# A change to a kernel

A Trainium2 kernel in raw Bass. Each change is traced through the code before it is run; then its result is given, and at the end why.

## The inputs

From the reference program:

~~~python
kernel_name = 'mk_gnn_preln_d4_gnn_r16_18b6f2'
~~~

The reference program's inputs, by name, type and shape:

~~~text
x: float32 [3125, 128]
src: int32 [100000]
dst: int32 [100000]
edge_attr_16: float32 [100000, 16]
edge_type_8: int32 [100000]
edge_weight: float32 [100000]
L0_gnn_W: float32 [128, 128]
L0_gnn_att_src: float32 [8, 16]
L0_gnn_att_dst: float32 [8, 16]
L0_gnn_bias: float32 [128]
L0_gnn_gamma: float32 [128]
L0_gnn_beta: float32 [128]
L1_gnn_comp1: float32 [8, 8]
L1_gnn_V1: float32 [8, 128, 128]
L1_gnn_bias1: float32 [128]
L1_gnn_comp2: float32 [8, 8]
L1_gnn_V2: float32 [8, 128, 128]
L1_gnn_bias2: float32 [128]
L2_gnn_Wq: float32 [128, 512]
L2_gnn_bq: float32 [512]
L2_gnn_Wk: float32 [128, 512]
L2_gnn_bk: float32 [512]
L2_gnn_Wv: float32 [128, 512]
L2_gnn_bv: float32 [512]
L2_gnn_Wskip: float32 [128, 128]
L2_gnn_bskip: float32 [128]
L2_gnn_Wbeta: float32 [384]
L2_gnn_gn_weight: float32 [128]
L2_gnn_gn_bias: float32 [128]
L2_gnn_gn_mean_scale: float32 [128]
L3_gnn_ee_w1: float32 [16, 128]
L3_gnn_ee_b1: float32 [128]
L3_gnn_ee_g1: float32 [128]
L3_gnn_ee_bb1: float32 [128]
L3_gnn_ee_w2: float32 [128, 128]
L3_gnn_ee_b2: float32 [128]
L3_gnn_mlp_w1: float32 [128, 128]
L3_gnn_mlp_b1: float32 [128]
L3_gnn_mlp_g1: float32 [128]
L3_gnn_mlp_bb1: float32 [128]
L3_gnn_mlp_w2: float32 [128, 128]
L3_gnn_mlp_b2: float32 [128]
L3_gnn_mlp_g2: float32 [128]
L3_gnn_mlp_bb2: float32 [128]
~~~

## The kernel

This version passes the check below. Parts that the changes do not touch are left out, as marked.

~~~python
from contextlib import ExitStack
import concourse.bass as bass
from concourse import mybir
F32 = mybir.dt.float32
I32 = mybir.dt.int32
ALU = mybir.AluOpType
ACT = mybir.ActivationFunctionType
AX_X = mybir.AxisListType.X
P = 128
N = 3125
E = 100000
D = 128
NT = -(-N // P)
NLAST = N - (NT - 1) * P
NP = NT * P
# ... lines 16 to 18 left out
K = 2 * SS
# ... lines 20 to 22 left out
assert ST + NT - 1 <= SS and SS == 4 * JB and SETS % NQ == 0
# ... lines 24 to 32 left out
PR = PC * PB
assert NB + TN - 1 <= PR and PR % 4 == 0
FAR, FLOOR = 2.0 ** 60, 2.0 ** 58
NW = NT * D
ARENA = 30720
def build(nc, t, out):
    ctx = ExitStack()
    with ctx:
# ... lines 41 to 43 left out
        def sem(name):
            stage_sems.append(nc.alloc_semaphore(name=name))
            return stage_sems[-1]
# ... lines 47 to 52 left out
        X = sb("X", [P, NW])
        H = sb("H", [P, NW])
        HT = sb("HT", [P, NP])
# ... lines 56 to 65 left out
        att = sb("att", [P, K * 8])
# ... lines 67 to 72 left out
        A = sb("arena", [P, ARENA])
        PS = ctx.enter_context(nc.psum_tensor("PS", [P, 4096], F32))
# ... lines 75 to 98 left out
        def bc_mid(ap, n):
            return ap.unsqueeze(1).to_broadcast([ap.shape[0], n, ap.shape[1]])
        def bcast_load(eng, dst, src):
            return eng.dma_start(dst, src.partition_broadcast(P))
        def load_tiles(eng, row, at, top):
            _, values = nc.values_load_multi_w_load_instructions(row[0:1, bass.ds(at, 4)], engines=[eng], min_val=0, max_val=top,
# ... lines 105 to 118 left out
        def stage_norm(name, table=False, then=None):
            s_cen, s_sq, s_var, s_std, s_h, s_t = (sem(name + x) for x in ("_cen", "_sq", "_var", "_std", "_h", "_t"))
            s_e, s_o, s_te = sem(name + "_e"), sem(name + "_o"), sem(name + "_te")
# ... lines 122 to 124 left out
            with nc.Block() as block:
                if table:
                    @block.sync
                    def _(sp):
                        sp.dma_start(es, edge_sum).then_inc(s_e, 16)
                        rows = tab_h.rearrange("(t p) f -> p t f", p=P)
                        for g, (a, b) in enumerate(GROUPS):
                            sp.wait_ge(s_h, g + 1)
                            sp.dma_start(rows[:, a:b, :], v3(H[:, a * D:b * D])).then_inc(s_o, 16)
                        sp.wait_ge(s_o, 112)
# ... lines 135 to 142 left out
                def _(dve):
                    ch = Chain(name + "_c", dve)
                    ch(dve.tensor_reduce(mu, v3(X[:]), AX_X, ALU.add))
# ... lines 146 to 149 left out
                    for g, (a, b) in enumerate(GROUPS):
                        dve.wait_ge(s_sq, g + 1)
                        ins = dve.tensor_reduce(var[:, a:b], v3(sq[:, a * D:b * D]), AX_X, ALU.add)
# ... lines 153 to 168 left out
                def _(act):
# ... lines 170 to 176 left out
                    if not table:
                        for g, (a, b) in enumerate(GROUPS):
                            act.wait_ge(s_t, g + 1)
                            nc.scalar.copy(HT[:, a * P:b * P], PS[:, a * P:b * P]).then_inc(s_te, 1)
# ... lines 181 to 211 left out
        def stage_begin():
# ... lines 213 to 241 left out
            assert o + 2 * NW <= 30464
            ad = A[:, 30464:30464 + NT * 8]
            with nc.Block() as block:
# ... lines 245 to 273 left out
                def _(pool):
# ... lines 275 to 292 left out
                    nc.gpsimd.tensor_tensor(v3(dsts), tab[:, :, 0:D], bc_mid(adb, NT), ALU.mult).then_inc(s_ad, 1)
                @block.scalar
                def _(act):
# ... lines 296 to 300 left out
                    for g, (a, b) in enumerate(GROUPS):
                        act.wait_ge(s_t, g + 1)
                        nc.scalar.copy(HT[:, a * P:b * P], PS[:, a * P:b * P]).then_inc(s_te, 1)
                    for g, (a, b) in enumerate(GROUPS):
                        act.wait_ge(s_mm, g + 1)
                        nc.scalar.copy(tab[:, a:b, 0:D], v3(PS[:, a * D:b * D])).then_inc(s_ev, 1)
                @block.vector
                def _(dve):
# ... lines 309 to 334 left out
                    ch(dve.tensor_reduce(mu, v3(X[:]), AX_X, ALU.add))
# ... lines 336 to 339 left out
                    for g, (a, b) in enumerate(GROUPS):
                        dve.wait_ge(s_sq, g + 1)
                        ins = dve.tensor_reduce(lvar[:, a:b], v3(sq[:, a * D:b * D]), AX_X, ALU.add)
# ... lines 343 to 361 left out
                    ch(dve.tensor_tensor(v3(srcs), tab[:, :, 0:D], bc_mid(asb, NT), ALU.mult))
                    dve.tensor_reduce(tab[:, :, D:D + 8], srcs.rearrange("p (t h c) -> p t h c", t=NT, c=16), AX_X,
# ... lines 364 to 371 left out
                    ch(dve.tensor_reduce(ad.rearrange("p (t h) -> p t h", h=8),
                                         dsts.rearrange("p (t h c) -> p t h c", t=NT, c=16), AX_X, ALU.add))
                @block.tensor
                def _(pe):
# ... lines 376 to 380 left out
                    project_tiles(pe, HT, w, s_mm, s_te)
# ... lines 382 to 392 left out
        def gather_sets(pool, name, table, idx, G, width, idx_now, full, frees):
# ... lines 394 to 397 left out
            def two_rounds(i, last):
                for r in range(2):
                    for q in range(NQ):
                        for f, per in frees:
# ... lines 402 to 405 left out
                            pool.sem_inc(s_dummy, 1)
# ... lines 407 to 409 left out
                        if q == 0:
                            pool.wait_ge(s_ix, i * 2 + r + 1)
                            pool.sem_inc(s_dummy, 1)
# ... lines 413 to 419 left out
            assert rounds % 2 == 0
# ... lines 421 to 423 left out
        def each_set(eng, step, between=()):
            at = 0
            for part in tuple(between) + (None,):
                with eng.Fori(at, at + 2 if part else SETS // NQ - 1) as i:
                    for q in range(NQ):
                        step(i, q, i * NQ + q, NQ)
                if part:
                    part()
                    at += 2
# ... lines 433 to 435 left out
        def after(i, q, n=1):
            return i + (q + n) // NQ, (q + n) % NQ, i * NQ + (q + n)
        def stage_aggregate(name, acc, chunks, heads=0, spill=None, width=D, table=None, idx=None,
                            edge_w=None):
            W = sum(chunks)
            o = acc[1]
            ACC = A[:, acc[0]:acc[0] + NT * W]
# ... lines 443 to 446 left out
            Y = [A[:, o + 8 * W * i:o + 8 * W * (i + 1)] for i in range(2)] if heads or edge_w is not None else None
            o += 16 * W if Y else 0
# ... lines 449 to 453 left out
            assert o + 128 <= ARENA, (name, o)
            RG = 4 if len(chunks) == 2 or edge_w is not None else 8
# ... lines 456 to 464 left out
            with nc.Block() as block:
# ... lines 466 to 485 left out
                if heads:
                    @block.gpsimd
                    def _(pool):
                        pool.sem_inc(y_done, CR)
                        with pool.Fori(0, SETS // NQ) as i:
                            for q in range(NQ):
# ... lines 492 to 494 left out
                                y3 = Y[q % 2].rearrange("p (k f) -> p k f", f=W)
                                g3 = G[:, q * 8 * width:(q + 1) * 8 * width].rearrange("p (k f) -> p k f", f=width)
                                p3 = att[:, bass.ds(s * (8 * heads), 8 * heads)].rearrange("p (k h) -> p k h", h=heads)
# ... lines 498 to 516 left out
                def _(act):
                    if heads == 4:
                        act.sem_inc(ya_done, CR)
                        with act.Fori(0, SETS // NQ) as i:
                            for q in range(NQ):
# ... lines 522 to 524 left out
                                act.sem_inc(s_dd, 1)
                                y3 = Y[q % 2].rearrange("p (k f) -> p k f", f=W)
                                for k in range(8):
                                    for h in (2, 3):
                                        o = 258 + (h - 2) * D
                                        ins = nc.scalar.activation(
                                            y3[:, k, o:o + D], G[:, (q * 8 + k) * width:(q * 8 + k) * width + D],
                                            ACT.Copy, scale=att[:, bass.ds(s * 32 + (k * 4 + h), 1)])
                                ins.then_inc(ya_done, 1)
                    if edge_w is not None:
                        act.sem_inc(r_done, CR)
                        with act.Fori(0, SETS // NQ) as i:
                            for q in range(NQ):
# ... lines 538 to 540 left out
                                act.sem_inc(s_dd, 1)
                                y3 = Y[q % 2].rearrange("p (k f) -> p k f", f=W)
# ... lines 543 to 553 left out
                def _(pe):
                    pe.sem_inc(sum_done, CR)
                    if edge_w is not None:
                        pe.sem_inc(z_done, CR)
# ... lines 558 to 565 left out
                    def step(i, q, s, more):
# ... lines 567 to 577 left out
                        for u in range(4):
                            ss = s * 4 + u
                            pe.wait_ge(add_done, ss * 2 + (2 - 2 * RG + CR))
                            for c, wc in enumerate(chunks):
                                b, at = region(q * 4 + u, c), sum(chunks[:c])
                                for g in range(2):
                                    k = 2 * u + g
                                    rhs = (Y[q % 2][:, k * W + at:k * W + at + wc] if Y else
# ... lines 586 to 594 left out
                def _(dve):
                    ch = Chain(name + "_c0", dve)
                    ch(dve.memset(ACC, 0.0))
                    if edge_w is not None:
                        ch(dve.memset(GE[0:32, :], 1.0))
                        for y in Y:
                            ch(dve.memset(y.rearrange("p (k f) -> p k f", f=W)[:, :, 2 * D:2 * D + 1], 1.0))
                        dve.sem_inc(s_ones, 1)
                    dve.sem_inc(add_done, CR)
                    def prepare(i, q, s, load=lambda: None):
                        dve.wait_ge(sum_done, s * 4 + (4 - 8 + CR))
                        if heads:
                            nc.vector.tensor_tensor(v3(M[q % 2]), bc_mid(iota_row[:], 8),
# ... lines 608 to 620 left out
                    def add_up(q, s, tiles):
                        for u, n in enumerate(tiles):
                            ss = s * 4 + u
                            dve.wait_ge(sum_done, ss + 1 + CR)
                            if heads == 8:
                                dve.wait_ge(add_done, ss * 2 + CR)
                                a = ACC[:, bass.ds(n * W, W)]
                                b = region(q * 4 + u, 0)
                                nc.vector.tensor_tensor(a, a, PS[:, b:b + W], ALU.add).then_inc(add_done, 2)
                                continue
                            for v in range(2):
                                dve.wait_ge(add_done, ss * 2 + (v - 1 + CR))
                                lo, hi = ((0, W // 2), (W // 2, W))[v]
                                b = region(q * 4 + u, v if lead == 2 else 0) + (0 if lead == 2 else lo)
                                a = ACC[:, bass.ds(n * W + lo, hi - lo)]
# ... lines 636 to 647 left out
        def stage_gat(ad, aside):
            LAG, RG = 8, 12
            CH = SETS // 4
            RS, W = 6, 136
# ... lines 652 to 657 left out
            ACC = A[:, o + 6144:o + 6144 + NT * W]
            o += 6144 + NT * W
            assert o <= 24576
            Y = [att[:, 1088 * i:1088 * (i + 1)].rearrange("p (k h c) -> p k h c", k=8, h=8) for i in range(2)]
            E = [HT[:, 2560 + 256 * i:2816 + 256 * i] for i in range(2)]
            EX = [att[:, 2560 + 256 * i:2816 + 256 * i] for i in range(2)]
            XS, SC, DX = (att[:, 3072 + 256 * i:3328 + 256 * i] for i in range(3))
            RST = att[:, 3840:4097]
            KEY = [att[:, 4104 + 128 * i:4232 + 128 * i] for i in range(2)]
            FM, LM = att[:, 4360:4488], att[:, 4488:4616]
            pq, f8 = att[:, 4616:4620], att[:, 4624:4632]
            e1 = [att[:, 4640 + 64 * i:4704 + 64 * i] for i in range(2)]
            o = 4768
            T33, L33, R33 = (att[0:2, o + 136 * i:o + 136 * i + 132] for i in range(3))
            o += 408
            F32_, LB, RB, PV, QV = (att[0:2, o + 128 * i:o + 128 * (i + 1)] for i in range(5))
            o += 640
            OH, BD = att[0:2, o:o + 128], att[0:2, o + 128:o + 136]
            mx, dd, fx = (att[0:2, o + 136 + 4 * i:o + 140 + 4 * i] for i in range(3))
            delta = att[0:2, o + 148:o + 150]
            r0 = att[0:2, o + 152:o + 152 + CH]
            assert o + 200 <= 6656
            kf, kl, cont = (HT[0:2, K * i:K * (i + 1)] for i in range(3))
# ... lines 681 to 695 left out
            with nc.Block() as block:
# ... lines 697 to 735 left out
                def _(act):
                    def onehots(s):
# ... lines 738 to 740 left out
                        nc.scalar.activation(MT[s % 2], DB[s % 2], ACT.Abs, bias=pidx[:, 0:1], scale=-1.0
                                             ).then_inc(s_ab, 1)
                        act.wait_ge(s_ab, s + 1)
                        nc.scalar.activation(MT[s % 2], MT[s % 2], ACT.Relu, bias=ones[:, 0:1], scale=-1.0
                                             ).then_inc(mt_done, 1)
                    def copy_weights(s):
# ... lines 747 to 750 left out
                        nc.scalar.copy(Y[s % 2][:, :, :, 16], w).then_inc(copy_done, 1)
                    onehots(0)
                    for s in range(SETS + LAG):
# ... lines 754 to 758 left out
                        if b == 0:
# ... lines 760 to 762 left out
                            nc.scalar.copy(XS, B7[:, 128:384]).then_inc(x_done, 1)
# ... lines 764 to 773 left out
                def _(dve):
# ... lines 775 to 796 left out
                    def masks(c):
# ... lines 798 to 800 left out
                        ch(dve.tensor_tensor(r, bc_mid(k[:, 1:P], 2), bc_mid(k[:, 0:P - 1], 2), ALU.not_equal))
# ... lines 802 to 804 left out
                        dve.sem_inc(mask_done, 1)
# ... lines 806 to 810 left out
                    def chain(c):
# ... lines 812 to 815 left out
                        dve.tensor_copy(l3[:, :, 1:33], bc_mid(link[:, sl], 4))
                        dve.tensor_copy(b3, bc_mid(back[:, sl], 4))
# ... lines 818 to 821 left out
                        dve.sem_inc(r_done, 1)
                        dve.tensor_tensor_scan(R33, L33, T33, -BIG, ALU.add, ALU.max)
                        ch(dve.tensor_tensor_scan(RB[:, ::-1], LB[:, ::-1], F32_[:, ::-1], -BIG, ALU.add, ALU.max))
                        ch(dve.tensor_tensor(p3, r3[:, :, 0:32], bc_mid(cont[:, sl], 4), ALU.add))
                        dve.tensor_tensor(q3[:, :, 0:31], rb3[:, :, 1:32], bc_mid(cont[:, 32 * c + 1:32 * c + 32], 4),
# ... lines 827 to 830 left out
                        dve.scalar_tensor_tensor(BD.rearrange("p (g h) -> p g h", g=2), bc_mid(fx, 2), -1.0,
                                                 bc_in(delta, 4), ALU.add, ALU.mult).then_inc(pq_ready, 1)
                    def maxima(c):
# ... lines 834 to 836 left out
                        dve.sem_inc(p_done, 1)
# ... lines 838 to 845 left out
                    def rescale(c):
                        n = dve.value_load(ntile[0:1, 16 * c:16 * c + 1], min_val=0, max_val=NT - 1)
                        a = ACC[:, bass.ds(n * W, W)].rearrange("p (h c) -> p h c", c=17)
                        dve.wait_ge(add_done, 16 * c + 1)
                        ch(dve.scalar_tensor_tensor(a, bc_in(f8, 17), 1.0, a, ALU.add, ALU.mult))
                    def add_up(s):
# ... lines 852 to 854 left out
                        for u, n in enumerate(tiles):
# ... lines 856 to 858 left out
                            a, b = ACC[:, bass.ds(n * W, W)], (ss % RS) * 512
                            dve.tensor_tensor(a, a, PS[:, b:b + W], ALU.add).then_inc(add_done, 1)
# ... lines 861 to 906 left out
                def _(pe):
# ... lines 908 to 947 left out
                    def sums(s, half):
                        for u in range(2 * half, 2 * half + 2):
# ... lines 950 to 953 left out
                            for g in range(2):
                                k = 2 * u + g
                                ins = nc.tensor.matmul(PS[:, b:b + W], M[s % 2][:, k * P:(k + 1) * P],
# ... lines 957 to 973 left out
        def stage_sum(name, table, rel, aside=None, plan=None):
            RG, RM, GROUPS_N = 16, 4, -(-ST // 4)
            G = A[:, 0:RG * 1024]
            M = [att[:, 1024 * i:1024 * (i + 1)] for i in range(RM)]
            src, typ = HT[:, 0:2 * ST].bitcast(I32), HT[:, 2 * ST:4 * ST].bitcast(I32)
            pos = HT[0:1, 2368:2368 + SS].bitcast(I32)
# ... lines 980 to 983 left out
            with nc.Block() as block:
# ... lines 985 to 1012 left out
                def _(dve):
# ... lines 1014 to 1019 left out
                    else:
                        dve.wait_ge(s_ix, 16)
                        dve.sem_inc(s_rows, 1)
# ... lines 1023 to 1041 left out
                def _(pe):
# ... lines 1043 to 1047 left out
                    for s in range(SETS):
# ... lines 1049 to 1051 left out
                        at = load_tiles(mybir.EngineType.PE, pos, s * 4, 4 * RG - 1)
# ... lines 1053 to 1055 left out
                        for u, (n, e) in enumerate(zip(tiles, at)):
# ... lines 1057 to 1064 left out
        def bn_vector(dve, ch, Z, gamma, beta, v, mean_scale=None, by_group=None):
# ... lines 1066 to 1071 left out
            for a, b in GROUPS:
                dve.tensor_tensor(v3(Z[:, a * D:b * D]), v3(Z[:, a * D:b * D]), bc_mid(mean, b - a), ALU.subtract
# ... lines 1074 to 1080 left out
            ch(dve.tensor_tensor(v3(Z), v3(Z), bc_mid(std, NT), ALU.mult))
            if by_group is None:
                ch(dve.tensor_tensor(v3(Z), v3(Z), bc_mid(beta, NT), ALU.add))
                return
            for a, b in GROUPS:
                z = v3(Z[:, a * D:b * D])
                dve.tensor_tensor(z, z, bc_mid(beta, b - a), ALU.add).then_inc(by_group, 1)
# ... lines 1088 to 1100 left out
        def stage_gat_end(ACC):
# ... lines 1102 to 1107 left out
            bias, gam, bet, mean, var, std = (A[:, o + D * i:o + D * (i + 1)] for i in range(6))
            with nc.Block() as block:
                @block.sync
                def _(sp):
                    bcast_load(sp, bias, t["L0_gnn_bias"]).then_inc(s_w, 16)
# ... lines 1113 to 1115 left out
                def _(dve):
# ... lines 1117 to 1124 left out
                    for a, b in GROUPS:
                        z = v3(Z[:, a * D:b * D])
                        dve.tensor_tensor(z, z, bc_mid(bias, b - a), ALU.add).then_inc(bn[0], 1)
# ... lines 1128 to 1137 left out
        class RelTable:
# ... lines 1139 to 1171 left out
            def scalar(self, act):
                for a in range(NT):
# ... lines 1174 to 1177 left out
                    nc.scalar.copy(self.tb[a % 4][:, 512:1024], PS[:, b:b + 512]).then_inc(self.s_ea, 1)
            def tensor(self, pe, s_te):
                pe.wait_ge(self.s_w, 16)
                for a in range(NT):
# ... lines 1182 to 1186 left out
                    for c in range(2):
                        b = (a % 4) * 1024 + 512 * c
                        ins = nc.tensor.matmul(PS[:, b:b + 512], HT[:, a * P:(a + 1) * P],
                                               self.wr[:, 512 * c:512 * (c + 1)], start=True, stop=True)
                    ins.then_inc(self.s_mm, 1)
        def stage_rel_end(name, bias_ap, then):
            s_w, s_h, s_t, s_te = (sem(name + x) for x in ("_w", "_h", "_t", "_te"))
            bias = A[:, ARENA - D:ARENA]
            with nc.Block() as block:
                @block.sync
                def _(sp):
                    bcast_load(sp, bias, bias_ap).then_inc(s_w, 16)
# ... lines 1199 to 1203 left out
                def _(dve):
                    ch = Chain(name + "_c", dve)
                    dve.wait_ge(s_w, 16)
                    ch(dve.tensor_tensor(v3(H[:]), v3(PS[:, 0:NW]), bc_mid(bias, NT), ALU.add))
# ... lines 1208 to 1215 left out
                def _(act):
                    for g in range(7):
                        a, b = 512 * g, min(512 * g + 512, NP)
                        act.wait_ge(s_t, g + 1)
                        nc.scalar.copy(HT[:, a:b], PS[:, a:b]).then_inc(s_te, 1)
                    then.scalar(act)
        def stage_edge_sum(name, ACC, bias_ap, base):
            s_w, s_b, s_t, s_te, s_mm, s_me, s_o = (
# ... lines 1224 to 1227 left out
            w2, b2, bias = (A[:, o + D * i:o + D * (i + 1)] for i in range(3))
            assert o + 3 * D <= ARENA
            with nc.Block() as block:
                @block.sync
                def _(sp):
                    sp.dma_start(w2, t["L3_gnn_ee_w2"]).then_inc(s_w, 16)
                    bcast_load(sp, b2, t["L3_gnn_ee_b2"]).then_inc(s_w, 16)
                    bcast_load(sp, bias, bias_ap).then_inc(s_w, 16)
                    sp.wait_ge(s_me, 7)
                    sp.dma_start(edge_sum, S).then_inc(s_o, 16)
                    sp.wait_ge(s_o, 16)
# ... lines 1239 to 1260 left out
                def _(act):
                    for g, (lo, hi) in enumerate(GROUPS):
                        act.wait_ge(s_t, g + 1)
                        b = (g % 4) * 512
                        nc.scalar.copy(FT[:, lo * P:hi * P], PS[:, b:b + (hi - lo) * P]).then_inc(s_te, 1)
                @block.vector
                def _(dve):
                    ch = Chain(name + "_c", dve)
                    dve.wait_ge(s_w, 48)
                    dve.tensor_tensor(v3(S), bc_in(a3[:, :, 2 * D], D), bc_mid(b2, NT), ALU.mult).then_inc(s_b, 1)
                    ch(dve.tensor_tensor(v3(X[:]), a3[:, :, 0:D], v3(X[:]), ALU.add))
                    ch(dve.tensor_tensor(v3(X[:]), v3(X[:]), bc_mid(bias, NT), ALU.add))
# ... lines 1273 to 1278 left out
        class Queries:
            def __init__(self):
# ... lines 1281 to 1291 left out
                assert o + 528 <= 23000
                self.crow = A[0:4, 26500:26500 + NP]
                self.src = att[0:PB, 0:PC * P]
# ... lines 1295 to 1350 left out
            def scalar_first(self, act):
# ... lines 1352 to 1358 left out
                for half in range(2):
                    act.wait_ge(self.s_b7, 3 + half)
                    nc.scalar.copy(idx_pair[:, 4 * PB * half:4 * PB * (half + 1)], PS[:, o:o + 4 * PB]
                                   ).then_inc(self.s_b7e, 1)
            def tensor(self, pe, s_te):
                pe.wait_ge(self.s_b7e, 4)
                for g in range(7):
                    n = self.width(g)
                    x = HT[:, 512 * g:512 * g + n]
# ... lines 1368 to 1384 left out
            def scalar(self, act):
                for g in range(7):
                    if g >= 4:
                        act.wait_ge(self.s_uo[g % 4], 16)
                    for h in (0, 2):
                        act.wait_ge(self.s_u, 4 * g + h + 1)
                        o, src = self.move(g, h)
                        nc.scalar.activation(o, src, ACT.Identity, bias=self.b[:, h:h + 1]).then_inc(self.s_ua, 1)
                    act.wait_ge(self.s_c, g + 1)
                    n = self.width(g)
                    nc.scalar.activation(self.crow[:, 512 * g:512 * g + n], PS[0:4, 3584:3584 + n], ACT.Identity,
                                         bias=self.beta).then_inc(self.s_ce, 1)
# ... lines 1397 to 1405 left out
        def stage_attention():
            NG, RG, RU, W = PR // 4, 12, 6, 129
            ACC = A[:, 0:TN4 * W]
            o = TN4 * W
            G = A[:, o:o + RG * 4 * W]
            o += RG * 4 * W
# ... lines 1412 to 1418 left out
            T = [A[:, o + 4 * W * i:o + 4 * W * (i + 1)].rearrange("p (u e) -> p u e", e=W) for i in range(2)]
            o += 8 * W
            nf, hot = att[:, 4096:4096 + PR], att[0:TN, 5120:5120 + PR]
            assert o <= ARENA
            reset, cp = att[:, 0:2 * PR], att[:, 2 * PR:3 * PR]
            r2 = reset.rearrange("p (j v) -> p j v", v=2)
            o = 3 * PR
            rm = [att[:, o + 8 * i:o + 8 * (i + 1)] for i in range(4)]
            rr = [att[:, o + 32 + 8 * i:o + 40 + 8 * i] for i in range(4)]
            dd = [att[:, o + 64 + 4 * i:o + 68 + 4 * i] for i in range(4)]
            ff = [att[:, o + 80 + 4 * i:o + 84 + 4 * i] for i in range(8)]
            ct = att[0:TN, o + 128:o + 256]
            ni = att[:, o + 256:o + 257].bitcast(I32)
            nb = att[:, o + 257:o + 258]
# ... lines 1433 to 1440 left out
            with nc.Block() as block:
# ... lines 1442 to 1460 left out
                def _(pool):
                    for g in range(NG):
                        if g >= RG:
                            pool.wait_ge(sum_done, 2 * (g - RG + 1))
                        for u in range(4):
                            o = ((g % RG) * 4 + u) * W
# ... lines 1467 to 1471 left out
                def _(pe):
# ... lines 1473 to 1478 left out
                    def turn(g):
# ... lines 1480 to 1482 left out
                        for u in range(4):
                            o, b = ((g % RG) * 4 + u) * W, (g % 2) * 512 + u * P
# ... lines 1485 to 1504 left out
                    def sums(g):
# ... lines 1506 to 1509 left out
                        for v in range(2):
                            if g:
                                pe.wait_ge(acc_done, 4 * (g - 1) + 2 * v + 2)
                            for u in (2 * v, 2 * v + 1):
                                o, b = ((g % RG) * 4 + u) * W, 3072 + 512 * v + (u % 2) * W
                                ins = nc.tensor.matmul(PS[:, b:b + W], PB_[g % 2][:, u * P:(u + 1) * P], G[:, o:o + W],
# ... lines 1516 to 1527 left out
                def _(act):
                    def move_turned(g):
# ... lines 1530 to 1532 left out
                        nc.scalar.copy(XT[g % 2], PS[:, (g % 2) * 512:(g % 2) * 512 + 512]).then_inc(xt_done, 1)
                    def mask(g):
# ... lines 1535 to 1537 left out
                        nc.scalar.activation(MK[g % 3], DB[g % 3], ACT.Abs, bias=nb, scale=FAR).then_inc(mask_done, 1)
                    def move_back(g):
# ... lines 1540 to 1543 left out
                        nc.scalar.copy(PB_[g % 2], PS[:, b:b + 512]).then_inc(pb_done, 1)
                    def weights(g):
# ... lines 1546 to 1548 left out
                        for u in range(4):
                            ins = nc.scalar.activation(PT[g % 2][:, u * P:(u + 1) * P], T[g % 2][:, u, 0:P], ACT.Exp,
                                                       bias=rr[g % 4][:, 2 * u + 1:2 * u + 2], scale=-1.0)
# ... lines 1552 to 1567 left out
                def _(dve):
                    ch = Chain("a_c", dve)
                    dve.memset(G.rearrange("p (k f) -> p k f", f=W)[:, :, D:W], 1.0).then_inc(s_one, 1)
# ... lines 1571 to 1574 left out
                    for i in range(2):
                        dve.memset(T[i][:, :, P:W], FLOOR)
# ... lines 1577 to 1589 left out
                    dve.sem_inc(s_cpe, 1)
# ... lines 1591 to 1602 left out
                    def maxima(g):
# ... lines 1604 to 1606 left out
                        m = rm[g % 4].rearrange("p (u v) -> p u v", v=2)[:, :, 1]
                        ch(dve.tensor_reduce(m, T[g % 2], AX_X, ALU.min))
                        before = rr[(g - 1) % 4][:, 7:8] if g else 0.0
                        ch(dve.tensor_tensor_scan(rr[g % 4], reset[:, 8 * g:8 * g + 8], rm[g % 4], before, ALU.add,
                                                  ALU.min))
                        r = rr[g % 4].rearrange("p (u v) -> p u v", v=2)
                        dve.tensor_tensor(dd[g % 4], r[:, :, 0], r[:, :, 1], ALU.subtract).then_inc(d_done, 1)
                    def add_up(g, u, n):
                        if u == 0:
                            dve.wait_ge(f_done, g + 1)
                        if u % 2 == 0:
                            dve.wait_ge(sum_done, 2 * g + u // 2 + 1)
                        if g or u:
                            dve.wait_ge(acc_done, 4 * g + u)
                        a = ACC[:, bass.ds(n * W, W)]
                        b = 3072 + 512 * (u // 2) + (u % 2) * W
                        dve.scalar_tensor_tensor(a, a, ff[g % 8][:, u:u + 1], PS[:, b:b + W], ALU.mult, ALU.add
                                                 ).then_inc(acc_done, 1)
                    for i in range(1, NG + 3):
                        if i >= 3:
                            tiles = load_tiles(mybir.EngineType.DVE, npair, 4 * (i - 3), TN - 1)
                            for u in range(4):
                                add_up(i - 3, u, tiles[u])
                        if i <= NG:
                            for u in range(4):
                                logits(i - 1, u)
# ... lines 1633 to 1648 stand in the diff
            rd, ra = A[:, o:o + 100], A[:, o + 100:o + 200]
# ... lines 1650 to 1664 stand in the diff
                    bcast_load(sp, gw, t["L2_gnn_gn_weight"]).then_inc(s_w, 16)
                    bcast_load(sp, gb, t["L2_gnn_gn_bias"]).then_inc(s_w, 16)
                    bcast_load(sp, gm, t["L2_gnn_gn_mean_scale"]).then_inc(s_w, 16)
                    sp.wait_ge(s_ae, 1)
                    sp.dma_start(a_rows, aR).then_inc(s_ar, 16)
                    sp.wait_ge(s_ar, 16)
                    sp.dma_start(aT.rearrange("h (t n) -> h t n", n=TW), a_rows.rearrange("t (h n) -> h t n", h=4)
                                 ).then_inc(s_ar, 16)
                @block.tensor
                def _(pe):
# ... lines 1675 to 1680 stand in the diff
                            if a >= 2:
                                pe.wait_ge(s_ze, a - 1)
                            for u in range(4):
                                b = (a % 2) * 512 + u * P
                                ins = nc.tensor.transpose(PS[:, b:b + P], a4[:, 4 * a + u, 0:D], ident[:])
                            ins.then_inc(s_zt, 1)
                        if a > 0:
                            c = a - 1
# ... lines 1689 to 1717 stand in the diff
                        act.wait_ge(s_gin, g + 1)
                        nc.scalar.activation(T1[:, a * D:b * D], OUT[:, a * D:b * D], ACT.Gelu).then_inc(s_gelu, 1)
# ... lines 1720 to 1726 stand in the diff
                def _(dve):
                    ch = Chain("t_c", dve)
                    den = a4[:, :, D]
                    ch(dve.tensor_scalar(rd, den, 1e-16, None, ALU.add))
                    ch(dve.reciprocal(rd, rd))
                    ch(dve.tensor_scalar(rd, rd, 0.25, None, ALU.mult))
                    dve.tensor_tensor(ra, den, rd, ALU.mult).then_inc(s_ra, 1)
                    def normalise(g):
                        lo, hi = GROUPS[g]
                        z = a4[:, 4 * lo:4 * hi, 0:D]
                        dve.tensor_tensor(z, z, bc_in(rd[:, 4 * lo:4 * hi], D), ALU.mult).then_inc(s_zn, 1)
                    normalise(0)
# ... lines 1739 to 1768 stand in the diff
                    for a, b in GROUPS:
                        c = slice(a * D, b * D)
                        dve.tensor_tensor(OUT[:, c], OUT[:, c], SK[:, c], ALU.add).then_inc(bn[0], 1)
                    ch(dve.tensor_tensor(X[:], X[:], H[:], ALU.add))
                    dve.wait_ge(bn[0], len(GROUPS))
                    bn_vector(dve, ch, OUT, gw, gb, (mean, var, std, bn), mean_scale=gm, by_group=s_gin)
                    for g, (a, b) in enumerate(GROUPS):
                        c = slice(a * D, b * D)
                        dve.wait_ge(s_gelu, g + 1)
                        dve.tensor_tensor(X[:, c], X[:, c], T1[:, c], ALU.add)
        EP, EQ = 125, E // 125
        class PairPlan:
            def __init__(self):
                self.s_ld, self.s_key, self.s_kb, self.s_n, self.s_st = (
                    sem("pp_" + x) for x in ("ld", "key", "kb", "n", "st"))
                self.last = H[0:1, 800:800 + NB].bitcast(I32)
                self.key, self.step = H[0:1, 1600:1600 + NB], H[0:1, 2400:2400 + NB]
                self.one = HT[0:1, 4 * ST:4 * ST + NB]
                self.keyb, self.junk = H[0:PB, 0:NB], H[0:PB, 800:800 + NB]
                o = 2784
                self.jf, self.ej, self.nf, self.oob = (HT[0:PB, o + PC * i:o + PC * (i + 1)] for i in range(4))
                self.n_i = HT[0:PB, o + 4 * PC:o + 5 * PC].bitcast(I32)
            def scalar(self, act):
                act.dma_start(self.last, t["dst"].rearrange("s (g e) -> (s g) e", g=2)[:, P - 1:P]
                              .rearrange("s o -> o s"), allow_slow_non_contiguous=True).then_inc(self.s_ld, 16)
                act.wait_ge(self.s_key, 1)
# ... lines 1795 to 1855 left out
        class RelationWeights:
            def __init__(self, base):
# ... lines 1858 to 1861 left out
                assert base + 4224 <= ARENA
# ... lines 1863 to 1890 left out
        class EdgeStatistics:
            def __init__(self):
# ... lines 1893 to 1896 left out
                self.at = A[0:EP, 16384:16384 + EQ * 16]
                B, o = att, 4096
# ... lines 1899 to 1909 left out
            def loads(self, sp):
                sp.dma_start(self.at, t["attr"].rearrange("(p q) f -> p (q f)", p=EP)).then_inc(self.s_ld, 16)
# ... lines 1912 to 1928 left out
            def tensor(self, pe):
                def column_sums():
                    pe.wait_ge(self.s_ld, 80)
                    for c in range(25):
                        ins = nc.tensor.matmul(PS[:, 3584:4096], ones[0:EP, :], self.at[:, c * 512:(c + 1) * 512],
                                               start=(c == 0), stop=(c == 24))
                    ins.then_inc(self.s_m, 1)
                def gram():
                    pe.wait_ge(self.s_cen, 1)
                    for c in range(100):
                        a = self.at[:, c * P:(c + 1) * P]
# ... lines 1940 to 1953 left out
            def vector(self, dve):
# ... lines 1955 to 1968 left out
                def centre():
                    dve.wait_ge(self.s_m, 1)
                    ch(dve.tensor_reduce(mean, PS[:, 3584:4096].rearrange("p (q f) -> p f q", f=16), AX_X, ALU.add))
                    ch(dve.tensor_scalar(mean, mean, 1.0 / E, None, ALU.mult))
                    ch(dve.tensor_tensor(self.dm, mean[0:16, :], ident[0:16, 0:16], ALU.mult))
                    ch(dve.tensor_reduce(self.mcol, self.dm, AX_X, ALU.add))
                    a3 = self.at.rearrange("p (q f) -> p q f", f=16)
                    dve.tensor_tensor(a3, a3, bc_mid(mean[0:EP, :], EQ), ALU.subtract).then_inc(self.s_cen, 1)
                def fold():
# ... lines 1978 to 1980 left out
                    ch(dve.tensor_reduce(cov, PS[0:16, 3712:3712 + P].rearrange("p (b f) -> p f b", f=16), AX_X,
# ... lines 1982 to 1996 left out
        def stage_gin_layer(name, Z, w_ap, vecs, last):
# ... lines 1998 to 2003 left out
            with nc.Block() as block:
# ... lines 2005 to 2017 left out
                def _(pe):
                    pe.wait_ge(s_w, 64)
                    transpose_tiles(pe, Z, s_h, s_t)
                    project_tiles(pe, HT, w, s_mm, s_te)
                    bn_tensor(pe, Z, SQ, bn)
                @block.scalar
                def _(act):
                    for g in range(7):
                        lo, hi = 512 * g, min(512 * g + 512, NP)
                        act.wait_ge(s_t, g + 1)
                        nc.scalar.copy(HT[:, lo:hi], PS[:, lo:hi]).then_inc(s_te, 1)
                    bn_scalar(act, Z, SQ, var, std, bn)
                @block.vector
                def _(dve):
                    ch = Chain(name + "_c", dve)
                    for lo, hi in GROUPS:
                        if last:
                            dve.sem_inc(s_h, 1)
# ... lines 2036 to 2040 left out
                    for g, (lo, hi) in enumerate(GROUPS):
                        dve.wait_ge(s_mm, g + 1)
                        c = slice(lo * D, hi * D)
                        dve.tensor_tensor(v3(Z[:, c]), v3(PS[:, c]), bc_mid(b, hi - lo), ALU.add).then_inc(bn[0], 1)
# ... lines 2045 to 2119 left out
~~~

## The check

Each version is built for the chip and then run in the instruction-level simulator with its race detector on. The run must end, and the outputs must be finite and agree with the reference within bounds. A version can fail by a data race, a semaphore race, a deadlock, NaN or inf, wrong values, a read of memory that it has not written, or a refusal by the build. The simulator fills memory that was never written with NaN and refuses most reads of bytes that still belong to an earlier tile. The race detector takes semaphore waits and drains, with what follows from them, as order. Queue order serves between TensorE's matmuls and transposes, except in the row-tile case below; on another engine it does not order a compute instruction's write after an earlier compute instruction's read, whatever the distance. It also counts as data races, when nothing orders them, two engines on one PSUM bank and 32-partition quadrant, reads included; two matmuls from different row tiles of one tiling mode into one bank and quadrant; and two Pool instructions in which different Q7 cores both read or both write the same 16 partitions, the cores being counted from each operand's start partition. A wait on an engine's compute instruction covers its earlier compute instructions. Most reads of SBUF or PSUM bytes last written under another tensor's name are refused, padding included.

## Change 1, to the kernel above

~~~diff
--- before.py
+++ after.py
@@ -1633,16 +1633,20 @@
                             maxima(i - 1)
             return ACC
         def stage_transformer_end(ACC):
-            names = ("w", "zn", "zt", "ze", "at", "ae", "o", "oe", "ske", "tm", "gr", "pk", "sig", "gin", "gelu")
-            s_w, s_zn, s_zt, s_ze, s_at, s_ae, s_o, s_oe, s_ske, s_tm, s_gr, s_pk, s_sig, s_gin, s_gelu = (
+            names = ("w", "zn", "zt", "ze", "at", "ae", "o", "oe", "ske", "gr", "pk", "sig", "gin", "gelu")
+            s_w, s_zn, s_zt, s_ze, s_at, s_ae, s_o, s_oe, s_ske, s_gr, s_pk, s_sig, s_gin, s_gelu = (
                 sem("t_" + x) for x in names)
             bn = bn_sems("t")
             s_ar, s_ra = sem("t_ar"), sem("t_ra")
             o = TN4 * 129
             OUT, SK, T1 = (A[:, o + NW * i:o + NW * (i + 1)] for i in range(3))
             o += 3 * NW
-            wv, wsk = A[:, o:o + 512], A[:, o + 512:o + 640]
-            bv = A[0:4, o + 640:o + 768]
+            W = D + 1
+            s_wc, s_gt = sem("t_wc"), sem("t_gt")
+            wv, wsk = att[:, 4608:4608 + 4 * W].rearrange("p (h f) -> p h f", h=4), att[:, 5124:5124 + W]
+            bv = att[0:4, 5253:5253 + W]
+            wprod, bdot = att[:, 5384:5896], att[:, 5900:5901]
+            go, gs = att[:, 5904:5904 + NT], att[:, 5936:5936 + NT]
             vec = [A[:, o + 768 + D * i:o + 896 + D * i] for i in range(10)]
             bsk, wb1, wb2, wb3, gw, gb, gm, mean, var, std = vec
             o += 768 + 1280
@@ -1650,15 +1654,14 @@
             gt, sg = A[:, o + 200:o + 225], A[:, o + 232:o + 257]
             zt = [A[:, o + 260 + 512 * i:o + 772 + 512 * i] for i in range(2)]
             aT, aR = att[0:4, 0:NP], att[0:TN4, NP:NP + P]
-            TM = [A[:, o + 1540 + 256 * i:o + 1796 + 256 * i] for i in range(2)]
-            assert o + 2052 <= ARENA
+            assert o + 1540 <= ARENA
             a4 = ACC.rearrange("p (t f) -> p t f", f=129)
             with nc.Block() as block:
                 @block.sync
                 def _(sp):
-                    sp.dma_start(wv, t["L2_gnn_Wv"]).then_inc(s_w, 16)
-                    sp.dma_start(wsk, t["L2_gnn_Wskip"]).then_inc(s_w, 16)
-                    sp.dma_start(bv, t["L2_gnn_bv"].rearrange("(h c) -> h c", h=4)).then_inc(s_w, 16)
+                    sp.dma_start(wv[:, :, 0:D], t["L2_gnn_Wv"].rearrange("i (h c) -> i h c", h=4)).then_inc(s_w, 16)
+                    sp.dma_start(wsk[:, 0:D], t["L2_gnn_Wskip"]).then_inc(s_w, 16)
+                    sp.dma_start(bv[:, 0:D], t["L2_gnn_bv"].rearrange("(h c) -> h c", h=4)).then_inc(s_w, 16)
                     bcast_load(sp, bsk, t["L2_gnn_bskip"]).then_inc(s_w, 16)
                     for i, w in enumerate((wb1, wb2, wb3)):
                         bcast_load(sp, w, t["L2_gnn_Wbeta"][i * D:(i + 1) * D]).then_inc(s_w, 16)
@@ -1675,6 +1678,7 @@
                     pe.wait_ge(s_ra, 1)
                     nc.tensor.transpose(PS[0:TN4, 1024:1024 + P], ra, ident[:]).then_inc(s_at, 1)
                     pe.wait_ge(s_w, 160)
+                    pe.wait_ge(s_wc, 1)
                     for a in range(NT + 1):
                         if a < NT:
                             pe.wait_ge(s_zn, a // 4 + 1)
@@ -1689,29 +1693,39 @@
                             if c >= 2:
                                 pe.wait_ge(s_oe, c - 1)
                                 pe.wait_ge(s_ske, c - 1)
+                                pe.wait_ge(s_gr, c - 1)
                             b = 3072 + (c % 2) * 512
-                            nc.tensor.matmul(PS[:, b:b + D], HT[:, c * P:(c + 1) * P], wsk, start=True, stop=True)
+                            nc.tensor.matmul(PS[:, b:b + W], HT[:, c * P:(c + 1) * P], wsk, start=True, stop=True)
                             b = 2048 + (c % 2) * 512
                             pe.wait_ge(s_ze, c + 1)
                             pe.wait_ge(s_ar, 32)
                             for h in range(4):
-                                nc.tensor.matmul(PS[:, b:b + D], zt[c % 2][:, h * P:(h + 1) * P],
-                                                 wv[:, h * D:(h + 1) * D], start=(h == 0), stop=False)
-                            nc.tensor.matmul(PS[:, b:b + D], aT[:, c * P:(c + 1) * P], bv, start=False, stop=True).then_inc(s_o, 1)
+                                nc.tensor.matmul(PS[:, b:b + W], zt[c % 2][:, h * P:(h + 1) * P],
+                                                 wv[:, h, :], start=(h == 0), stop=False)
+                            nc.tensor.matmul(PS[:, b:b + W], aT[:, c * P:(c + 1) * P], bv, start=False, stop=True).then_inc(s_o, 1)
                     pe.wait_ge(s_ske, NT)
+                    pe.wait_ge(s_gr, NT)
                     bn_tensor(pe, OUT, T1, bn)
                 @block.scalar
                 def _(act):
                     act.wait_ge(s_at, 1)
                     nc.scalar.copy(aR, PS[0:TN4, 1024:1024 + P]).then_inc(s_ae, 1)
-                    for a in range(NT):
-                        act.wait_ge(s_zt, a + 1)
-                        if a >= 2:
-                            act.wait_ge(s_o, a - 1)
-                        nc.scalar.copy(zt[a % 2].rearrange("p (h u n) -> p u h n", h=4, u=4),
-                                       PS[:, (a % 2) * 512:(a % 2) * 512 + 512]
-                                       .rearrange("p (u h n) -> p u h n", u=4, h=4)).then_inc(s_ze, 1)
-                    act.wait_ge(s_gr, NT)
+                    for a in range(NT + 1):
+                        if a < NT:
+                            act.wait_ge(s_zt, a + 1)
+                            if a >= 2:
+                                act.wait_ge(s_o, a - 1)
+                            nc.scalar.copy(zt[a % 2].rearrange("p (h u n) -> p u h n", h=4, u=4),
+                                           PS[:, (a % 2) * 512:(a % 2) * 512 + 512]
+                                           .rearrange("p (u h n) -> p u h n", u=4, h=4)).then_inc(s_ze, 1)
+                        if a > 0:
+                            c = a - 1
+                            act.wait_ge(s_o, c + 1)
+                            b = 2048 + (c % 2) * 512
+                            nc.scalar.copy(OUT[:, c * D:(c + 1) * D], PS[:, b:b + D])
+                            nc.scalar.activation(go[:, c:c + 1], PS[:, b + D:b + W], ACT.Identity, bias=bdot
+                                                 ).then_inc(s_oe, 1)
+                    act.wait_ge(s_gt, 1)
                     nc.scalar.activation(sg, gt, ACT.Sigmoid).then_inc(s_sig, 1)
                     bn_scalar(act, OUT, T1, var, std, bn)
                     for g, (a, b) in enumerate(GROUPS):
@@ -1720,7 +1734,8 @@
                 @block.gpsimd
                 def _(pool):
                     for c in range(NT):
-                        pool.wait_ge(s_tm, 2 * c + 2)
+                        pool.wait_ge(s_oe, c + 1)
+                        pool.wait_ge(s_ske, c + 1)
                         sk = SK[:, c * D:(c + 1) * D]
                         nc.gpsimd.tensor_tensor(sk, sk, OUT[:, c * D:(c + 1) * D], ALU.subtract).then_inc(s_pk, 1)
                 @block.vector
@@ -1739,30 +1754,29 @@
                     dve.wait_ge(s_w, 160)
                     dve.tensor_tensor(wb1, wb1, wb3, ALU.add)
                     ch(dve.tensor_tensor(wb2, wb2, wb3, ALU.subtract))
-                    for a in range(NT + 3):
+                    w3 = wprod.rearrange("p (h f) -> p h f", h=4)
+                    ch(dve.tensor_tensor(w3, wv[:, :, 0:D], bc_mid(wb1, 4), ALU.mult))
+                    ch(dve.tensor_reduce(wv[:, :, D], w3, AX_X, ALU.add))
+                    dve.tensor_tensor(w3[:, 0, :], wsk[:, 0:D], wb2, ALU.mult)
+                    dve.tensor_tensor(w3[:, 1, :], bsk, wb2, ALU.mult)
+                    ch(dve.tensor_tensor(w3[0:4, 2, :], bv[:, 0:D], wb1[0:4, :], ALU.mult))
+                    dve.tensor_reduce(wsk[:, D:W], w3[:, 0, :], AX_X, ALU.add)
+                    dve.tensor_reduce(bdot, w3[:, 1, :], AX_X, ALU.add)
+                    ch(dve.tensor_reduce(bv[:, D:W], w3[0:4, 2, :], AX_X, ALU.add))
+                    dve.sem_inc(s_wc, 1)
+                    for a in range(NT + 1):
                         if a % 4 == 0 and a // 4 + 1 < len(GROUPS):
                             normalise(a // 4 + 1)
-                        if 1 <= a <= NT:
+                        if a >= 1:
                             c = a - 1
                             dve.wait_ge(s_o, c + 1)
                             b = (c % 2) * 512
-                            dve.tensor_copy(OUT[:, c * D:(c + 1) * D], PS[:, 2048 + b:2048 + b + D]).then_inc(s_oe, 1)
                             dve.tensor_tensor(SK[:, c * D:(c + 1) * D], PS[:, 3072 + b:3072 + b + D], bsk, ALU.add
                                               ).then_inc(s_ske, 1)
-                        if 2 <= a <= NT + 1:
-                            c = a - 2
-                            dve.wait_ge(s_ske, c + 1)
-                            dve.wait_ge(s_oe, c + 1)
-                            if c >= 2:
-                                dve.wait_ge(s_gr, c - 1)
-                            dve.tensor_tensor(TM[c % 2][:, 0:D], OUT[:, c * D:(c + 1) * D], wb1, ALU.mult
-                                              ).then_inc(s_tm, 1)
-                            dve.tensor_tensor(TM[c % 2][:, D:2 * D], SK[:, c * D:(c + 1) * D], wb2, ALU.mult
-                                              ).then_inc(s_tm, 1)
-                        if a >= 3:
-                            c = a - 3
-                            dve.wait_ge(s_tm, 2 * c + 2)
-                            dve.tensor_reduce(gt[:, c:c + 1], TM[c % 2], AX_X, ALU.add).then_inc(s_gr, 1)
+                            dve.tensor_copy(gs[:, c:c + 1], PS[:, 3072 + b + D:3072 + b + W]).then_inc(s_gr, 1)
+                    dve.wait_ge(s_gr, NT)
+                    dve.wait_ge(s_oe, NT)
+                    dve.tensor_tensor(gt, go, gs, ALU.add).then_inc(s_gt, 1)
                     dve.wait_ge(s_sig, 1)
                     dve.wait_ge(s_pk, NT)
                     ch(dve.tensor_tensor(v3(SK), v3(SK), bc_in(sg, D), ALU.mult))
~~~

### Trace

1. Hunks in order.
 - Names: semaphore `tm` removed; `s_wc` and `s_gt` added; `W = D + 1` = 129. `wv`, `wsk`, `bv` move from `A` to `att` with a 129th column; `wprod`, `bdot`, `go`, `gs` are new in `att`.
 - `TM` is removed and the space assert becomes `o + 1540`. The loads of `wv`, `wsk`, `bv` go into columns 0:D.
 - PE: adds `pe.wait_ge(s_wc, 1)`, waits on `s_gr`, and 129-wide matmuls into banks 4/5 and 6/7.
 - ACT: takes over the `OUT` evacuation and writes `go`; it waits on `s_gt` where it waited on `s_gr`.
 - Pool: waits on `s_oe` and `s_ske` where it waited on `s_tm`.
 - DVE: builds the extra weight columns, evacuates `SK` and `gs`, and forms `gt`.

2. Space in `att`. `wv` is 4608:5124, `wsk` 5124:5253, `bv` 5253:5382, `wprod` 5384:5896, `bdot` 5900, `go` 5904:5929, `gs` 5936:5961. None overlap. `aT` is 0:3200 and `aR` 3200:3328, both below 4608. `att` is `K * 8` wide. N, E and `g=2` give ST = 391; ST + 24 = 415 rounds to SS = 416, so K = 832 and the width is 6656, matching the assert `o + 200 <= 6656`. The new end, 5961, fits.

3. Space in `A`. The start is 100*129 = 12900, plus 3*3200 = 22500, plus 2048 = 24548. `zt[1]` ends at offset 1284, so 1540 is ample and 26088 < 30720.

4. Can the loads into `att` meet leftovers of the attention stage (`nf` at 4096, `hot` at 5120)? They sit in a new `nc.Block()`, as do the loads of `bsk` and `wb1` into `A` bytes the attention stage also used. Block's closing code is not printed, but the order between stages is the one every stage's first load needs; the change alters no protocol there.

5. Load count: `wv`, `wsk`, `bv`, `bsk`, three of `wb`, `gw`, `gb`, `gm` are ten DMAs, 160 in all. DVE's `dve.wait_ge(s_w, 160)` precedes every read of them. Destination `wv[:, :, 0:D]` is [128,4,128] with step 129 and a contiguous last dim; the source `i (h c) -> i h c` has the same shape. `att` is one tensor, so the name does not change between writer and reader.

6. Weight columns on DVE. `wb1` is added without `ch`, then `ch(... wb2 ...)` is waited on, which covers both. `w3` = `wv`*`wb1` is chained, and the reduce into `wv[:, :, D]` ([P,4], step 129) is chained. Is the overwrite of `w3[:, 0, :]` ordered after that reduce's read? The chained reduce closes it: `ch` takes an already issued instruction, so its wait follows. The three products end in a `ch` on the third, which covers the first two before the reduces. The last `ch` on `bv[:, D:W]` covers `wsk[:, D:W]` and `bdot`, and only then comes `dve.sem_inc(s_wc, 1)`. The Trainium skill warns that the VectorE drain does not make a read-after-write safe without a semaphore; each dependent pair here has one.

7. Operand shapes. The `bv` product is on partitions 0:4: `w3[0:4, 2, :]`, `bv[:, 0:D]` and `wb1[0:4, :]` are all [4,128]. Inputs all start at partition 0, so no quadrant mismatch arises. `wsk[:, D:W]` is [P,1] from [P,128].

8. PE reads of column D. `pe.wait_ge(s_wc, 1)` stands before the loop, so `wv`, `wsk` and `bv` are complete in all 129 columns. Each output is 129 fp32 in a 512-column bank: 2048, 2560, 3072 and 3584 are bank starts. The five-matmul group starts with `start=(h == 0)` and ends with `stop=True`, and the skip product is in another bank. The one-bank limit holds.

9. PSUM reuse, run by hand. At c = 2 PE waits for `s_oe`, `s_ske`, `s_gr` >= 1 before writing banks 6 and 4. ACT's `s_oe` increment is on the `go` activation, which follows the `OUT` copy from the same bank; a wait on it covers both. DVE's `s_ske` and `s_gr` cover its two reads of bank 6. At c = 24 the waits are for 23, the reads of c = 22. In the other direction, DVE and ACT wait for `s_o` >= c + 1; the skip matmul has no increment, but matmuls complete in order, so the `s_o` on the later one covers it. ACT reads only banks 4/5 (and 0/1), DVE only 6/7, so the two readers never share a bank.

10. Could the shared ACT loop deadlock? PE a=0 and a=1 raise `s_zt` to 1 and 2, needing only `s_zn`. ACT a=0 makes `s_ze` 1. ACT a=1 makes `s_ze` 2, then waits for `s_o` 1; PE gives that at a=1 with `s_ze` >= 1. PE a=2 waits for `s_ze` 1, raises `s_zt` 3, then c=1 gives `s_o` 2. ACT a=2 waits for `s_zt` 3 and `s_o` 1, raises `s_ze` 3, then takes c=1. PE a=3 needs `s_ze` 2, and c=2 needs `s_oe` 1, which ACT gave during its a=1 trip. Last trip: PE a=25 runs c=24 with `s_ze` 25 from ACT a=24, and ACT a=25 takes `s_o` 25. No cycle.

11. `normalise` against that loop: `normalise(1)` is at DVE a=0 and `normalise(2)` at a=4, before the wait for `s_o` 4. PE a=8 needs `s_zn` 3, after producing `s_o` 7; it does not depend on anything later in DVE. a=24 has 7 < 7 false, and PE needs `s_zn` 7, given by `normalise(6)` at a=20.

12. `zt[a % 2]` rewrite: ACT a waits for `s_o` >= a - 1, which follows PE's read of c = a - 2. Transposes into banks 0/1 still wait for `s_ze` a - 1. The `s_ae` copy stays ahead of ACT's loop.

13. Removed waits. Pool no longer waits on `s_tm`; it now waits on `s_oe` c+1 (`OUT` slice by ACT) and `s_ske` c+1 (`SK` slice by DVE), the two writers. DVE's old `s_oe` and `s_ske` waits guarded `TM` only. DVE later rewrites `SK` after `s_pk` NT and `OUT` after having waited for `s_oe` NT.

14. The gate. `dve.wait_ge(s_gr, NT)` covers `gs` and `dve.wait_ge(s_oe, NT)` covers `go`; all 25 columns of each are written. `s_gt` then releases the sigmoid. Is `bdot` ready for ACT? ACT follows `s_o`, which follows PE's `s_wc` wait, so the order is transitive. `bn_tensor` reads `OUT` behind `bn[0]`, raised after `s_sig`, hence after all evacuations; PE also waits for `s_gr` NT.

15. Values. The old gate was `OUT`·(w1+w3) + `SK`·(w2-w3). The new `go` is z·(Wv·wb1) + a·(bv·wb1) + bsk·wb2, and `gs` is h·(Wskip·wb2). Since `SK` is the product plus `bsk`, the sums are equal. Does the bias of the skip count twice? No: `gs` reads the raw PSUM column without it. Precision stays fp32.

16. Semaphores: one fewer and two more, a net of one. Each is raised by one engine or by DMAs counted in full. No use of `TM` or `s_tm` is left in the printed lines.

17. Weighing: no fault found. The riskiest new access is ACT's read of banks 4/5 at `b + D`, closed by `act.wait_ge(s_o, c + 1)` before it and `pe.wait_ge(s_oe, c - 1)` after. The remaining risk lies in unprinted helpers. The forecast is a pass.

Verdict before the run: it passes the check (chance of passing: 88 in 100).

### Result

The version passed the check. It also gave the right result on a Trainium2 chip.

## Why change 1 passed

A near version failed with a data race:

~~~text
PsumBankConflict: PSUM bank conflict (core 0): Activation READ(PS) and the earlier DVE READ(PS) both use PSUM bank 4, partitions 0-31, and nothing orders them: the earlier instruction is DVE instruction #7743 and engine Activation is only synchronized with DVE instructions through #7740.
Prior Instruction I-71822 : DVE TensorScalarPtr out=[dt.float32@att_set+5904:[[6656, 128], [1, 1]]] in=[dt.float32@PS_set+2176:[[4096, 128], [1, 1]], dt.float32@att_set+5900:[[6656, 128], [1, 1]]] op0=AluOpType.add reverse0=False op1=AluOpType.bypass reverse1=False apply_transpose=False is_tensor_scalar_addr=False is_scalar_tensor_tensor=False is_tensor_tensor_scan=False negate_second_output=False 
[cut]
~~~

From that version to this one:

~~~diff
--- before.py
+++ after.py
@@ -1723,5 +1723,7 @@
                             act.wait_ge(s_o, c + 1)
                             b = 2048 + (c % 2) * 512
-                            nc.scalar.copy(OUT[:, c * D:(c + 1) * D], PS[:, b:b + D]).then_inc(s_oe, 1)
+                            nc.scalar.copy(OUT[:, c * D:(c + 1) * D], PS[:, b:b + D])
+                            nc.scalar.activation(go[:, c:c + 1], PS[:, b + D:b + W], ACT.Identity, bias=bdot
+                                                 ).then_inc(s_oe, 1)
                     act.wait_ge(s_gt, 1)
                     nc.scalar.activation(sg, gt, ACT.Sigmoid).then_inc(s_sig, 1)
@@ -1772,7 +1774,7 @@
                             dve.tensor_tensor(SK[:, c * D:(c + 1) * D], PS[:, 3072 + b:3072 + b + D], bsk, ALU.add
                                               ).then_inc(s_ske, 1)
-                            dve.tensor_scalar(go[:, c:c + 1], PS[:, 2048 + b + D:2048 + b + W], bdot, None, ALU.add)
                             dve.tensor_copy(gs[:, c:c + 1], PS[:, 3072 + b + D:3072 + b + W]).then_inc(s_gr, 1)
                     dve.wait_ge(s_gr, NT)
+                    dve.wait_ge(s_oe, NT)
                     dve.tensor_tensor(gt, go, gs, ALU.add).then_inc(s_gt, 1)
                     dve.wait_ge(s_sig, 1)
~~~

The place most likely to break is PSUM banks 4 and 5, where column D of each output tile sits beside its 128 data columns. Both must be evacuated. In this version ACT takes both: `nc.scalar.copy(OUT[...], PS[:, b:b + D])`, then `nc.scalar.activation(go[:, c:c + 1], PS[:, b + D:b + W], ...)`. DVE's evacuation reads only 3072 upward, banks 6 and 7. PE rewrites bank 4 at c = 2 only after `pe.wait_ge(s_oe, c - 1)`, and the increment now sits on ACT's second read.

The near version read column D on DVE. The message prints that read: `PS_set+2176` is 2048 + 128, and `att_set+5904` is `go` column 0, so c = 0. The partner is cut; it is likely ACT's `OUT` copy of c = 0. Both engines waited only for `s_o`, which orders them after PE but not with each other.

The deciding rule is in the message: two engines reading one bank and quadrant must be ordered. The Trainium skill agrees: ScalarE-read against VectorE-read raises `PSUM_COLLISION` on trn2 when they overlap, even at disjoint columns. The near version on a chip: not run. The added `dve.wait_ge(s_oe, NT)` orders the sum that forms `gt` after ACT's `go` writes.

The trace in hindsight. The forecast was right. Step 9 decided it: ACT and DVE evacuate different banks, the separation the near version lacked. Step 17's two lines only order ACT with PE; they do not keep DVE out of banks 4 and 5.

Step 9 is false in "ACT reads only banks 4/5 (and 0/1)": the `aR` copy reads column 1024, bank 2, before the loop. Step 13 is false in "guarded `TM` only": those waits ordered the products' reads of `OUT` and `SK`; `s_gr` guarded the reuse of `TM`.

Step 4 rests on Block's closing code and step 14 partly on `bn_tensor`, both left out. For these inputs the simulator pass settles both doubts within its rules, and the chip run gave right values.

To carry over. When a matmul output gains a column that a second consumer wants, check which engine reads each part of that bank: two engines reading disjoint columns of one bank and quadrant still need an order, or one engine must take both reads.
